# A change to a kernel

A Trainium2 kernel in Tile for eight cores. Each change is traced through the code before it is run; then its result is given, and at the end why.

## The inputs

From the reference program:

~~~python
kernel_name = 'mk_conv_preact_d1_conv_nchw512_a931c7'
_drawn_inputs = setup_float32
def setup_float32(seed: int = 0):
    np.random.seed(seed)
    _w = jnp.asarray
    def _rec_inputs():
        import jax
        import jax.numpy as jnp
        _gk = jax.random.key(0)
        x = -7.109e-05 + 0.9999 * jax.random.normal(jax.random.fold_in(_gk, 1), (8, 512, 128, 128), jnp.float32)
        return x
    x = _rec_inputs()
    def _L0_conv_setup():
        import jax, jax.numpy as jnp
        import numpy as np
        GROUPS = 32
        C = 512
        CG = C // GROUPS
        B, H, W = (8, 128, 128)
        EPS = 1e-05
        def _gn(x, w, b):
            m = jnp.mean(x, axis=(2, 3), keepdims=True)
            v = jnp.mean((x - m) ** 2, axis=(2, 3), keepdims=True)
            xn = (x - m) * jax.lax.rsqrt(v + EPS)
            return xn * w[None, :, None, None] + b[None, :, None, None]
        def _conv1x1(x, w, b):
            return jnp.einsum('nchw,oc->nohw', x, w) + b[None, :, None, None]
        key = jax.random.key(0)
        ks = jax.random.split(key, 12)
        s = lambda k, shape: jax.random.normal(k, shape, dtype=jnp.float32) * 0.05
        return {'x': jax.random.normal(ks[0], (B, C, H, W), dtype=jnp.float32), 'w_cc': s(ks[1], (CG, 2 * CG)), 'b_cc': s(ks[2], (CG,)), 'gn1_w': jnp.ones((CG,), jnp.float32), 'gn1_b': jnp.zeros((CG,), jnp.float32), 'w_s1': s(ks[3], (CG, CG)), 'b_s1': s(ks[4], (CG,)), 'w_ph': s(ks[5], (CG, CG)), 'b_ph': s(ks[6], (CG,)), 'w_pw': s(ks[7], (CG, CG)), 'b_pw': s(ks[8], (CG,)), 'w_s3': s(ks[9], (CG, CG, 3, 3)), 'b_s3': s(ks[10], (CG,)), 'gn2_w': jnp.ones((CG,), jnp.float32), 'gn2_b': jnp.zeros((CG,), jnp.float32)}
    _L0_conv_all = _L0_conv_setup()
    _L0_conv_in = {k: v for k, v in _L0_conv_all.items() if k in ('w_cc', 'b_cc', 'gn1_w', 'gn1_b', 'w_s1', 'b_s1', 'w_ph', 'b_ph', 'w_pw', 'b_pw', 'w_s3', 'b_s3', 'gn2_w', 'gn2_b', )}
    del _L0_conv_all
    return {
        "x": x,
        "L0_conv_w_cc": _L0_conv_in["w_cc"],
        "L0_conv_b_cc": _L0_conv_in["b_cc"],
        "L0_conv_gn1_w": _L0_conv_in["gn1_w"],
        "L0_conv_gn1_b": _L0_conv_in["gn1_b"],
        "L0_conv_w_s1": _L0_conv_in["w_s1"],
        "L0_conv_b_s1": _L0_conv_in["b_s1"],
        "L0_conv_w_ph": _L0_conv_in["w_ph"],
        "L0_conv_b_ph": _L0_conv_in["b_ph"],
        "L0_conv_w_pw": _L0_conv_in["w_pw"],
        "L0_conv_b_pw": _L0_conv_in["b_pw"],
        "L0_conv_w_s3": _L0_conv_in["w_s3"],
        "L0_conv_b_s3": _L0_conv_in["b_s3"],
        "L0_conv_gn2_w": _L0_conv_in["gn2_w"],
        "L0_conv_gn2_b": _L0_conv_in["gn2_b"],
    }
def setup_float32(seed=0):
    import zlib
    import numpy as np
    out = dict(_drawn_inputs(seed))
    spreads = {'L0_conv_gn1_w': (1.0, 0.2),
     'L0_conv_gn1_b': (0.0, 0.8),
     'L0_conv_gn2_w': (1.0, 0.6),
     'L0_conv_gn2_b': (0.0, 0.8)}
    factors = {'L0_conv_w_s1': 22.983,
     'L0_conv_b_s1': 8.0,
     'L0_conv_w_ph': 8.0,
     'L0_conv_b_ph': 8.0,
     'L0_conv_w_pw': 8.0,
     'L0_conv_b_pw': 8.0,
     'L0_conv_b_s3': 64.0}
    for name, (base, spread) in spreads.items():
        noise = np.random.default_rng([zlib.crc32(name.encode()), seed]).standard_normal(out[name].shape)
        drawn = base * np.exp(spread * noise) if base else spread * noise
        out[name] = jnp.asarray(drawn.astype(out[name].dtype))
    for name, factor in factors.items():
        out[name] = (out[name] * factor).astype(out[name].dtype)
    return out
def setup_inputs():
    return {k: jnp.asarray(v).astype(jnp.bfloat16) for k, v in setup_float32(0).items()}
~~~

## The kernel

This version passes the check below.

~~~python
import numpy as np
from concourse import mybir
import concourse.bass as bass
from concourse.replica_groups import get_dma_mask_from_physical, logical_to_physical_core_id
BF = mybir.dt.bfloat16
F32 = mybir.dt.float32
ALU = mybir.AluOpType
ACTF = mybir.ActivationFunctionType
AX = mybir.AxisListType
STEPS = 36
ROOT = 4
SPLIT = 2
SLOTS = 4
GROUPS = 256
NPIX = 16384
EPS = 1e-5
assert 7 * STEPS + ROOT == GROUPS
def input_shard_spec():
    return {}
def _low_bit(mask):
    return mask & -mask
def _tables():
    p = np.arange(128)
    rb, c = p // 16, p % 16
    same = (rb[:, None] == np.arange(8)[None, :]).astype(np.float32)
    dn = (rb[:, None] + 1 == np.arange(8)[None, :]).astype(np.float32)
    up = (rb[:, None] - 1 == np.arange(8)[None, :]).astype(np.float32)
    mask = np.concatenate([same, dn, up], 1)
    avg_all = np.full((128, 128), 1.0 / (128 * 2048), np.float32)
    avg_ch = (c[:, None] == c[None, :]).astype(np.float32) / 8.0
    rep = np.zeros((128, 128), np.float32)
    rep[:16] = (np.arange(16)[:, None] == c[None, :])
    return np.concatenate([mask, avg_all, avg_ch, rep], 1).astype(np.float32)
def kernel(tc, ins, outs):
    nc = tc.nc
    x, out = ins["x"], outs[0]
    xv = x[:, :, :, :].rearrange("b (g c) (s r q) w -> (b g) r c s (q w)", c=16, r=8, q=2)
    ov = out[:, :, :, :].rearrange("b (g c) (s r q) w -> (b g) r c s (q w)", c=16, r=8, q=2)
    pid_sp = nc.sync.partition_id()
    pid_act = nc.scalar.partition_id()
    order_dep = mybir.DependencyInfo(mybir.DependencyClass.NoSync, mybir.DependencyReason.DATA)
    sync_dep = mybir.DependencyInfo(mybir.DependencyClass.Sync, mybir.DependencyReason.DATA)
    tab = nc.inline_tensor(_tables(), "tab")
    from contextlib import ExitStack
    with ExitStack() as es:
        const = es.enter_context(tc.tile_pool(name="const", bufs=1))
        work = es.enter_context(tc.tile_pool(name="work", bufs=2))
        small = es.enter_context(tc.tile_pool(name="small", bufs=4))
        ypool = es.enter_context(tc.tile_pool(name="yp", bufs=3, space=bass.MemoryType.PSUM))
        ppool = es.enter_context(tc.tile_pool(name="pp", bufs=1, space=bass.MemoryType.PSUM))
        qpool = es.enter_context(tc.tile_pool(name="pq", bufs=1, space=bass.MemoryType.PSUM))
        NX = 7
        stores = []
        xts = [const.tile([128, 16, 128], BF, name=f"xt{i}") for i in range(NX)]
        def load(k):
            xt = xts[k % NX]
            src = xv[bass.ds((pid_act * STEPS + (ROOT - 1 - k + GROUPS)) % GROUPS, 1)]
            d = nc.scalar.dma_start(out=xt[:].rearrange("p (s q) w -> p s (q w)", q=2), in_=src.rearrange("g r c s f -> (g r) c s f"),
                                **({"cond": (pid_act != 0)} if k >= ROOT else {}))
            if stores:
                tc.add_manual_dep(d.ins, stores[-1].ins.name, order_dep, reason="a semaphore of the loads holds no store back")
        def flat(t):
            return t[:].rearrange("p h w -> p (h w)")
        def mat(ap):
            return ap.rearrange("p r o -> p (r o)")
        warmup = const.tile([128, 512], BF, name="warmup")
        nc.vector.memset(warmup[:], 0.0)
        for t in xts[ROOT:]:
            nc.vector.memset(t[:], 0.0)
        def param(n):
            return ins["L0_conv_" + n]
        wT = const.tile([16, 2, 16], BF, name="wT")
        w1 = const.tile([16, 16], BF, name="w1")
        nc.sync.dma_start(out=w1[:], in_=param("w_s1")[:, :])
        nc.sync.dma_start(out=wT[:, 0], in_=param("w_ph")[:, :].rearrange("o j -> j o"))
        nc.sync.dma_start(out=wT[:, 1], in_=param("w_pw")[:, :].rearrange("o j -> j o"))
        b1 = const.tile([16, 1], BF, name="b1")
        nc.gpsimd.dma_start(out=b1[:], in_=param("b_s1")[:].rearrange("(c o) -> c o", o=1))
        vb = const.tile([128, 5], BF, name="vb")
        for i, n in enumerate(["b_ph", "b_pw", "gn1_b", "gn2_w", "gn2_b"]):
            nc.gpsimd.dma_start(out=vb[:, i:i + 1], in_=param(n)[:].rearrange("(r c o) -> r c o", r=1, o=1).to_broadcast([8, 16, 1]))
        w3c = const.tile([16, 16, 9], BF, name="w3c")
        nc.sync.dma_start(out=w3c[:], in_=param("w_s3")[:, :, :, :].rearrange("o c a b -> c o (a b)"))
        T = const.tile([128, 24 + 3 * 128], F32, name="T")
        nc.sync.dma_start(out=T[:], in_=tab[:, :])
        mask, avg_all, avg_ch = T[:, 0:24], T[:, 24:152], T[:, 152:280]
        w3b = const.tile([128, 16, 9], BF, name="w3b")
        rep = const.tile([16, 128], BF, name="rep")
        mhalf = const.tile([128, 1], F32, name="mhalf")
        nc.vector.memset(mhalf[:], -0.5)
        epst = const.tile([128, 2], F32, name="epst")
        nc.vector.memset(epst[:, 0:1], 0.0)
        nc.vector.memset(epst[:, 1:2], EPS)
        warm = const.tile([128, 1], F32, name="warm")
        w1r = const.tile([16, 8, 16], BF, name="w1r")
        wTr = const.tile([16, 2, 8, 16], BF, name="wTr")
        comp = const.tile([128, 34], F32, name="comp")
        vec = const.tile([128, 5], F32, name="vec")
        whc = const.tile([128, 32], F32, name="whc")
        wh = const.tile([128, 8, 16], BF, name="wh")
        ww = const.tile([128, 8, 16], BF, name="ww")
        pb = const.tile([128, 2], F32, name="pb")
        cw = const.tile([128, 1], F32, name="cw")
        gn2w, gn2b = vec[:, 3:4], vec[:, 4:5]
        def gate_weights_mm():
            nc.vector.tensor_copy(w1r[:], w1[:].rearrange("k (r c) -> k r c", r=1).to_broadcast([16, 8, 16]))
            nc.vector.tensor_copy(wTr[:], wT[:].rearrange("k s (r o) -> k s r o", r=1).to_broadcast([16, 2, 8, 16]))
            pc = qpool.tile([128, 512], F32, name="pq")
            nc.tensor.matmul(pc[:, 0:32], mat(w1r[:]), wT[:].rearrange("k s o -> k (s o)"), start=True, stop=True)
            for s in range(2):
                nc.tensor.matmul(pc[:, 32 + s:33 + s], mat(wTr[:, s]), b1[:], start=True, stop=True)
            nc.vector.tensor_copy(rep[:], T[0:16, 280:408])
            nc.tensor.matmul(pc[:, 64:208], rep[:], w3c[:].rearrange("c o t -> c (o t)"), start=True, stop=True)
            return pc
        def gate_weights(pc):
            nc.vector.tensor_copy(comp[:], pc[:, 0:34])
            nc.vector.tensor_scalar(whc[:], comp[:, 0:32], 1.0 / 128, None, ALU.mult)
            nc.vector.tensor_copy(ww[:], whc[:, 16:32].rearrange("p (r o) -> p r o", r=1).to_broadcast([128, 8, 16]))
            same3 = mask[:, 0:8].rearrange("p (r o) -> p r o", o=1).to_broadcast([128, 8, 16])
            nc.vector.tensor_tensor(wh[:], whc[:, 0:16].rearrange("p (r o) -> p r o", r=1).to_broadcast([128, 8, 16]), same3, ALU.mult)
        def biases():
            nc.vector.tensor_copy(vec[:], vb[:])
            nc.vector.tensor_tensor(pb[:], comp[:, 32:34], vec[:, 0:2], ALU.add)
        def channel_weight():
            nc.scalar.activation(cw[:], vec[:, 2:3], ACTF.Sigmoid)
        wown = const.tile([128, 3, 8, 16], BF, name="wown")
        wadj = [const.tile([128, 3, 8, 16], BF, name=f"wadj{q}") for q in range(2)]
        wcor = [const.tile([128, 3, 2, 16], BF, name=f"wcor{q}") for q in range(2)]
        t1 = [const.tile([128, 3, 8, 16], BF, name=f"t1{q}") for q in range(2)]
        t2 = [const.tile([128, 3, 8, 16], BF, name=f"t2{q}") for q in range(2)]
        def taps(a, n):
            return w3b[:, :, 3 * a:3 * a + 3].rearrange("p (r o) b -> p b r o", r=1).to_broadcast([128, 3, n, 16])
        def band(i):
            return mask[:, 8 * i:8 * i + 8].rearrange("p (b r o) -> p b r o", b=1, o=1).to_broadcast([128, 3, 8, 16])
        def conv_weights(pc):
            nc.vector.tensor_copy(w3b[:].rearrange("p o t -> p (o t)"), pc[:, 64:208])
            nc.vector.tensor_tensor(wown[:], taps(1, 8), band(0), ALU.mult)
        def conv_weights_adjacent(eng, q):
            eng.tensor_tensor(t1[q][:], taps(2 - 2 * q, 8), band(0), ALU.mult)
            eng.tensor_tensor(t2[q][:], taps(2 * q, 8), band(1 + q), ALU.mult)
            eng.tensor_tensor(wadj[q][:], t1[q][:], t2[q][:], ALU.add)
            eng.memset(wcor[q][:], 0.0)
            eng.tensor_tensor(wcor[q][:, :, q:q + 1, :], taps(2 * q, 1),
                              mask[:, 7 - 7 * q:8 - 7 * q].rearrange("p (b r o) -> p b r o", b=1, r=1).to_broadcast([128, 3, 1, 16]), ALU.mult)
        def warm_pe(n):
            y = ypool.tile([128, 2, 4, 128], F32, name="y")
            for _ in range(n):
                nc.tensor.matmul(y[:, 0], warmup[:, 0:128], warmup[:], start=True, stop=True)
        NSX = 2
        sxs = [const.tile([128, 16, 132], BF, name=f"sx{i}") for i in range(NSX)]
        for t in sxs:
            nc.vector.memset(t[:, :, 0:2], 0.0)
            nc.vector.memset(t[:, :, 130:132], 0.0)
        slots = [[const.tile([128, 2048], BF, name=f"slot{i}_{r}") for r in range(7)] for i in range(SLOTS)]
        all_slots = [t[:] for s in slots for t in s]
        cc = es.enter_context(tc.collective(replica_groups=[list(range(8))], shared_outs=all_slots, sems=SLOTS * 8 + 1 + 7 * SPLIT))
        recv = [cc.sems[7 * i:7 * i + 7] for i in range(SLOTS)]
        cred = cc.sems[7 * SLOTS:8 * SLOTS]
        sig = cc.sems[8 * SLOTS]
        early = [cc.sems[8 * SLOTS + 1 + 7 * i:8 * SLOTS + 8 + 7 * i] for i in range(SPLIT)]
        def half(ap, h):
            return ap.rearrange("p (a b q) w -> p b a q w", b=2, q=2)[:, h]
        def fhalf(ap, h):
            return ap.rearrange("p (a b f) -> p b a f", a=4, b=2)[:, h]
        def block(ap, h):
            return ap[:, 1024 * h:1024 * h + 1024]
        def plane(ap, h, q):
            return ap.rearrange("p (a b q) w -> p b q a w", b=2, q=2)[:, h, q]
        def store(i, tile_ap, h=None):
            if h is None:
                dst, src = ov[i], tile_ap.rearrange("p (s f) -> p s f", s=8)
            else:
                dst, src = ov[i].rearrange("r c (a b) f -> r b c a f", b=2)[:, h], block(tile_ap, h).rearrange("p (a f) -> p a f", a=4)
            d = nc.sync.dma_start(out=dst, in_=src, cond=(pid_sp == 0))
            if len(stores) >= 4:
                tc.add_manual_dep(d.ins, stores[-4].ins.name, sync_dep, reason="keep the queues short for the signals")
            stores.append(d)
        class Group:
            def __init__(self, k):
                self.x = xts[k % NX]
        live = [Group(k) for k in range(STEPS)]
        def halve(k):
            g = live[k]
            g.h1 = work.tile([128, 16, 64], F32, name="h1", bufs=1)
            (nc.gpsimd if k else nc.vector).tensor_tensor(g.h1[:], g.x[:, :, 0:64], g.x[:, :, 64:128], ALU.add)
        def square(k):
            g = live[k]
            g.st = small.tile([128, 2], F32, name="st")
            junk = work.tile([128, 2048], BF, name="junk", bufs=1)
            nc.scalar.activation(junk[:], flat(g.x), ACTF.Square, accum_out=g.st[:, 1:2])
        def rowsum(k):
            g = live[k]
            g.rows = small.tile([128, 16], F32, name="rows")
            nc.vector.tensor_reduce(g.rows[:], g.h1[:], AX.X, ALU.add)
            nc.vector.tensor_reduce(g.st[:, 0:1], g.rows[:], AX.X, ALU.add)
        def stats_mm(k, pp):
            g = live[k]
            g.pp = pp
            nc.tensor.matmul(pp[:, 144:146], avg_all, g.st[:], start=True, stop=True)
        def stats_var(k):
            g = live[k]
            g.me = small.tile([128, 2], F32, name="me")
            nc.vector.tensor_tensor(g.me[:], g.pp[:, 144:146], epst[:], ALU.add)
            var = small.tile([128, 1], F32, name="var")
            nc.vector.scalar_tensor_tensor(var[:], g.me[:, 0:1], g.me[:, 0:1], g.me[:, 1:2], ALU.mult, ALU.subtract, reverse1=True)
            g.rs = small.tile([128, 1], F32, name="rs")
            nc.gpsimd.tensor_tensor(g.rs[:], var[:], mhalf[:], ALU.pow)
            g.m128 = small.tile([128, 1], F32, name="m128")
            nc.vector.tensor_scalar(g.m128[:], g.me[:, 0:1], 128.0, None, ALU.mult)
        def normalise(k):
            g = live[k]
            g.xn = work.tile([128, 16, 128], BF, name="xn")
            nc.vector.tensor_scalar(flat(g.xn), flat(g.x), g.me[:, 0:1], g.rs[:], ALU.subtract, ALU.mult)
        def normalise_rows(k):
            g = live[k]
            g.rowsn = small.tile([128, 16], BF, name="rowsn")
            nc.vector.tensor_scalar(g.rowsn[:], g.rows[:], g.m128[:], g.rs[:], ALU.subtract, ALU.mult)
        def gate_mm(k, pp):
            g = live[k]
            g.pg = pp
            for j in range(16):
                nc.tensor.matmul(pp[:, 0:128], mat(ww[:]), g.xn[:, j, :], start=(j == 0), stop=(j == 15))
            nc.tensor.matmul(pp[:, 128:144], mat(wh[:]), g.rowsn[:], start=True, stop=True)
        def gates(k):
            g = live[k]
            g.pw = small.tile([128, 128], BF, name="pw")
            nc.scalar.activation(g.pw[:], g.pg[:, 0:128], ACTF.Sigmoid, bias=pb[:, 1:2])
            g.ph = small.tile([128, 16, 2], BF, name="ph")
            nc.scalar.activation(g.ph[:], g.pg[:, 128:144].rearrange("p (h t) -> p h t", t=1).to_broadcast([128, 16, 2]),
                                 ACTF.Sigmoid, bias=pb[:, 0:1])
        def gate_w(k, h=None):
            g = live[k]
            if not h:
                g.sx1 = work.tile([128, 16, 128], BF, name="sx1", bufs=1)
            if h is None:
                nc.vector.tensor_tensor(g.sx1[:], g.xn[:], g.pw[:].rearrange("p (r w) -> p r w", r=1).to_broadcast([128, 16, 128]), ALU.mult)
            else:
                nc.vector.tensor_tensor(half(g.sx1[:], h), half(g.xn[:], h),
                                        g.pw[:].rearrange("p (a q w) -> p a q w", a=1, q=1).to_broadcast([128, 4, 2, 128]), ALU.mult)
        def gate_h(k, h=None):
            g = live[k]
            g.sx = sxs[k % NSX]
            for q in [slice(0, 16)] if h is None else [slice(2 * h + q, 16, 4) for q in range(2)]:
                n = 16 if h is None else 4
                nc.vector.tensor_tensor(g.sx[:, q, 2:130].rearrange("p h (w t) -> p h w t", t=2),
                                        g.sx1[:, q, :].rearrange("p h (w t) -> p h w t", t=2),
                                        g.ph[:, q, :].rearrange("p h (w t) -> p h w t", w=1).to_broadcast([128, n, 64, 2]), ALU.mult)
        def weigh(k):
            g = live[k]
            g.xc = work.tile([128, 16, 128], BF, name="xc")
            nc.scalar.activation(flat(g.xc), flat(g.xn), ACTF.Identity, scale=cw[:])
        def mains(k, h):
            g = live[k]
            if h == 0:
                g.y = []
                g.bst = small.tile([128, 4, 6], F32, name="bst")
            y = ypool.tile([128, 2, 4, 128], F32, name="y")
            g.y.append(y)
            for i in range(2):
                for q in range(2):
                    src, W = (plane(g.sx[:], h, 1 - q), wadj[q]) if i else (plane(g.sx[:], h, q), wown)
                    for b in range(3):
                        nc.tensor.matmul(y[:, q], mat(W[:, b]), src[:, :, 1 + b:129 + b], start=(i == 0 and b == 0), stop=(i == 1 and b == 2))
                        yield
        def corners(k, h):
            g = live[k]
            y = g.y[h]
            for b in range(3):
                for q in range(2):
                    src = plane(g.sx[:], 1 - h, 1 - q)
                    n = 4 if q != h else 3
                    o, i = (4 - n, 0) if q == 0 else (0, 4 - n)
                    K = slice(96, 128) if q == 0 else slice(0, 32)
                    M = slice(0, 32) if q == 0 else slice(96, 128)
                    nc.tensor.matmul(y[M, q, o:o + n, :], wcor[q][K, b].rearrange("p r o -> p (r o)"),
                                     src[K, i:i + n, 1 + b:129 + b], start=False, stop=True, skip_group_check=True)
        def conv_stats(k, h):
            g = live[k]
            for q in range(2):
                nc.vector.bn_stats(g.bst[:, 2 * h + q, :], g.y[h][:, q].rearrange("p s w -> p (s w)"))
        def conv_aggr(k):
            g = live[k]
            g.mv = small.tile([128, 2], F32, name="mv")
            nc.vector.bn_aggr(g.mv[:], g.bst[:].rearrange("p a b -> p (a b)"))
            nc.vector.scalar_tensor_tensor(g.mv[:, 1:2], g.mv[:, 0:1], g.mv[:, 0:1], g.mv[:, 1:2], ALU.mult, ALU.add)
        def conv_mm(k):
            g = live[k]
            g.pq = qpool.tile([128, 512], F32, name="pq")
            nc.tensor.matmul(g.pq[:, 0:2], avg_ch, g.mv[:], start=True, stop=True)
        def conv_scale(k):
            g = live[k]
            me2 = small.tile([128, 2], F32, name="me2")
            nc.vector.tensor_tensor(me2[:], g.pq[:, 0:2], epst[:], ALU.add)
            var2 = small.tile([128, 1], F32, name="var2")
            nc.vector.scalar_tensor_tensor(var2[:], me2[:, 0:1], me2[:, 0:1], me2[:, 1:2], ALU.mult, ALU.subtract, reverse1=True)
            rs2 = small.tile([128, 1], F32, name="rs2")
            nc.gpsimd.tensor_tensor(rs2[:], var2[:], mhalf[:], ALU.pow)
            g.me2, g.rs2 = me2, rs2
        def conv_shift(k):
            g = live[k]
            g.a2 = small.tile([128, 1], F32, name="a2")
            nc.vector.tensor_scalar(g.a2[:], g.rs2[:], gn2w, None, ALU.mult)
            g.b2 = small.tile([128, 1], F32, name="b2")
            nc.vector.scalar_tensor_tensor(g.b2[:], g.me2[:, 0:1], g.a2[:], gn2b, ALU.mult, ALU.subtract, reverse1=True)
        def spatial(k, h):
            g = live[k]
            if h == 0:
                g.s = work.tile([128, 16, 128], BF, name="s")
                g.res = work.tile([128, 2048], BF, name="res")
            nc.scalar.activation(half(g.s[:], h).rearrange("p a q w -> p q a w"), g.y[h][:], ACTF.Sigmoid, bias=g.b2[:], scale=g.a2[:])
        def product(k, h):
            g = live[k]
            nc.vector.tensor_tensor(fhalf(flat(g.s), h), fhalf(flat(g.s), h), fhalf(flat(g.xc), h), ALU.mult)
        def residual(k, h):
            g = live[k]
            out = fhalf(g.res[:], h) if k >= SPLIT else block(g.res[:], h).rearrange("p (a f) -> p a f", a=4)
            (nc.gpsimd if k >= SPLIT else nc.vector).tensor_tensor(out, fhalf(flat(g.s), h), fhalf(flat(g.x), h), ALU.add)
        def send(k, h=None):
            res = live[k].res
            sk = slots[k % SLOTS]
            sems = early[k] if h == 0 else recv[k % SLOTS]
            def part(t):
                return t[:] if h is None else block(t[:], h)
            for arm in tc.SwitchCoreId([mybir.EngineType.Pool], n=128):
                rank = arm.logical % 8
                root = arm.logical - rank
                rp = logical_to_physical_core_id(root)
                if rank:
                    if k >= SLOTS:
                        cc.wait_inc(cred[k % SLOTS], 1, block_collective=True)
                    cc.remote_dma(part(sk[rank - 1]), part(res), remote_sem=sems[rank - 1], pid=rp % 8,
                                  routing_id=arm.pa.rid, dma_engine_mask=get_dma_mask_from_physical(int(arm), rp))
                else:
                    peers = [logical_to_physical_core_id(root + r) for r in range(1, 8)]
                    if k == 0 and not h:
                        cc.wait_entry_barrier(synchronizes=all_slots)
                    if k > SLOTS:
                        cc.wait_inc(sig, 7, block_collective=True)
                    if k >= SLOTS:
                        for i, p in enumerate(peers):
                            cc.remote_sem_update(cred[k % SLOTS], pid=p % 8, routing_id=arm.pa.rid,
                                                 dma_engine_mask=_low_bit(get_dma_mask_from_physical(rp, p)),
                                                 release=[sk[i][:]], local_sem=sig)
                    if k == STEPS - 1:
                        cc.wait_inc(sig, 7, block_collective=True)
                    for i, p in enumerate(peers):
                        cc.wait_inc(sems[i], get_dma_mask_from_physical(p, rp).bit_count(), acquire=[part(sk[i])])
            if k < ROOT:
                store(ROOT - 1 - k, res[:], h)
            for r in range(7):
                store((r + 1) * STEPS + ROOT - 1 - k, sk[r][:], h)
        def step(k):
            def on(f, j, *args):
                if 0 <= j < STEPS:
                    f(j, *args)
            on(conv_stats, k - 1, 1)
            on(normalise_rows, k + 1)
            on(conv_aggr, k - 1)
            on(normalise, k + 1)
            on(weigh, k)
            on(square, k + 2)
            if k + NX - 3 < STEPS:
                load(k + NX - 3)
            m0 = mains(k, 0) if k < STEPS else iter(())
            for _ in range(8):
                next(m0, None)
            on(conv_mm, k - 1)
            for _ in m0:
                pass
            on(conv_scale, k - 1)
            on(rowsum, k + 2)
            on(conv_shift, k - 1)
            on(corners, k, 0)
            on(conv_stats, k, 0)
            pp = ppool.tile([128, 512], F32, name="pp") if k + 1 < STEPS else None
            on(gate_mm, k + 1, pp)
            on(stats_mm, k + 2, pp)
            on(spatial, k - 1, 0)
            on(gates, k + 1)
            on(spatial, k - 1, 1)
            on(halve, k + 3)
            on(product, k - 1, 0)
            if k <= SPLIT:
                on(residual, k - 1, 0)
                on(send, k - 1, 0)
                on(product, k - 1, 1)
                on(residual, k - 1, 1)
                on(send, k - 1, 1)
            on(stats_var, k + 2)
            on(gate_w, k + 1)
            if k > SPLIT:
                on(residual, k - 1, 0)
                on(product, k - 1, 1)
            on(gate_h, k + 1)
            if k < STEPS:
                for _ in mains(k, 1):
                    pass
            on(corners, k, 1)
            if k > SPLIT:
                on(residual, k - 1, 1)
                on(send, k - 1)
        def fill():
            load(0)
            load(1)
            nc.scalar.activation(warm[:], mhalf[:], ACTF.Sigmoid)
            warm_pe(12)
            halve(0)
            square(0)
            halve(1)
            load(2)
            square(1)
            pc = gate_weights_mm()
            warm_pe(4)
            rowsum(0)
            pp = ppool.tile([128, 512], F32, name="pp")
            stats_mm(0, pp)
            warm_pe(6)
            gate_weights(pc)
            stats_var(0)
            conv_weights(pc)
            conv_weights_adjacent(nc.gpsimd, 0)
            conv_weights_adjacent(nc.gpsimd, 1)
            normalise(0)
            normalise_rows(0)
            biases()
            pp = ppool.tile([128, 512], F32, name="pp")
            gate_mm(0, pp)
            load(3)
            gates(0)
            channel_weight()
            rowsum(1)
            stats_mm(1, pp)
            warm_pe(5)
            load(4)
            square(2)
            gate_w(0, 0)
            gate_h(0, 0)
            gate_w(0, 1)
            gate_h(0, 1)
            for _ in mains(0, 0):
                pass
            corners(0, 0)
            stats_var(1)
            normalise(1)
            normalise_rows(1)
            weigh(0)
            halve(2)
            m1 = mains(0, 1)
            for _ in range(6):
                next(m1)
            pp = ppool.tile([128, 512], F32, name="pp")
            gate_mm(1, pp)
            for _ in m1:
                pass
            conv_stats(0, 0)
            gates(1)
            rowsum(2)
            stats_mm(2, pp)
            corners(0, 1)
            gate_w(1)
            gate_h(1)
            stats_var(2)
            halve(3)
        E = mybir.EngineType
        with tc.manual_schedule(engines={E.PE, E.DVE, E.Activation, E.Pool}):
            fill()
            for k in range(1, STEPS + 1):
                step(k)
~~~

## The check

Each version is built for the chip and then run in the instruction-level simulator with its race detector on. The run must end, and the outputs must be finite and agree with the reference within bounds. A version can fail by a data race, a semaphore race, a deadlock, NaN or inf, wrong values, a read of memory that it has not written, or a refusal by the build. The simulator fills memory that was never written with NaN and refuses most reads of bytes that still belong to an earlier tile. Tile gives a tile its slot at its first write; tiles of one tag take their slots in the order in which the code first writes them, while other ready work may be reordered; a deadlock over slots is found when the kernel is built. The race detector takes semaphore waits and drains, with what follows from them, as order. Queue order serves between TensorE's matmuls and transposes, except in the row-tile case below; on another engine it does not order a compute instruction's write after an earlier compute instruction's read, whatever the distance. It also counts as data races, when nothing orders them, two engines on one PSUM bank and 32-partition quadrant, reads included; two matmuls from different row tiles of one tiling mode into one bank and quadrant; and two Pool instructions in which different Q7 cores both read or both write the same 16 partitions, the cores being counted from each operand's start partition. A wait on an engine's compute instruction covers its earlier compute instructions. Most reads of SBUF or PSUM bytes last written under another tensor's name are refused, padding included.

## Change 1, to the kernel above

~~~diff
--- before.py
+++ after.py
@@ -1,3 +1,4 @@
+import ml_dtypes
 import numpy as np
 from concourse import mybir
 import concourse.bass as bass
@@ -9,7 +10,7 @@
 AX = mybir.AxisListType
 STEPS = 36
 ROOT = 4
-SPLIT = 2
+SPLIT = 3
 SLOTS = 4
 GROUPS = 256
 NPIX = 16384
@@ -28,9 +29,8 @@
     mask = np.concatenate([same, dn, up], 1)
     avg_all = np.full((128, 128), 1.0 / (128 * 2048), np.float32)
     avg_ch = (c[:, None] == c[None, :]).astype(np.float32) / 8.0
-    rep = np.zeros((128, 128), np.float32)
-    rep[:16] = (np.arange(16)[:, None] == c[None, :])
-    return np.concatenate([mask, avg_all, avg_ch, rep], 1).astype(np.float32)
+    rep = (np.arange(16)[:, None] == c[None, :])
+    return mask, np.concatenate([avg_all, avg_ch], 1).astype(np.float32), rep.astype(ml_dtypes.bfloat16)
 def kernel(tc, ins, outs):
     nc = tc.nc
     x, out = ins["x"], outs[0]
@@ -40,7 +40,7 @@
     pid_act = nc.scalar.partition_id()
     order_dep = mybir.DependencyInfo(mybir.DependencyClass.NoSync, mybir.DependencyReason.DATA)
     sync_dep = mybir.DependencyInfo(mybir.DependencyClass.Sync, mybir.DependencyReason.DATA)
-    tab = nc.inline_tensor(_tables(), "tab")
+    tab_mask, tab_avg, tab_rep = [nc.inline_tensor(t, n) for t, n in zip(_tables(), ("tab_mask", "tab_avg", "tab_rep"))]
     from contextlib import ExitStack
     with ExitStack() as es:
         const = es.enter_context(tc.tile_pool(name="const", bufs=1))
@@ -49,14 +49,14 @@
         ypool = es.enter_context(tc.tile_pool(name="yp", bufs=3, space=bass.MemoryType.PSUM))
         ppool = es.enter_context(tc.tile_pool(name="pp", bufs=1, space=bass.MemoryType.PSUM))
         qpool = es.enter_context(tc.tile_pool(name="pq", bufs=1, space=bass.MemoryType.PSUM))
-        NX = 7
+        NX = 6
         stores = []
         xts = [const.tile([128, 16, 128], BF, name=f"xt{i}") for i in range(NX)]
         def load(k):
             xt = xts[k % NX]
             src = xv[bass.ds((pid_act * STEPS + (ROOT - 1 - k + GROUPS)) % GROUPS, 1)]
             d = nc.scalar.dma_start(out=xt[:].rearrange("p (s q) w -> p s (q w)", q=2), in_=src.rearrange("g r c s f -> (g r) c s f"),
-                                **({"cond": (pid_act != 0)} if k >= ROOT else {}))
+                                    **({"cond": (pid_act != 0)} if k >= NX else {}))
             if stores:
                 tc.add_manual_dep(d.ins, stores[-1].ins.name, order_dep, reason="a semaphore of the loads holds no store back")
         def flat(t):
@@ -65,27 +65,28 @@
             return ap.rearrange("p r o -> p (r o)")
         warmup = const.tile([128, 512], BF, name="warmup")
         nc.vector.memset(warmup[:], 0.0)
-        for t in xts[ROOT:]:
-            nc.vector.memset(t[:], 0.0)
         def param(n):
             return ins["L0_conv_" + n]
         wT = const.tile([16, 2, 16], BF, name="wT")
         w1 = const.tile([16, 16], BF, name="w1")
+        rep = const.tile([16, 128], BF, name="rep")
+        w3c = const.tile([16, 16, 9], BF, name="w3c")
+        mask = const.tile([128, 24], F32, name="mask")
+        avg = const.tile([128, 256], F32, name="avg")
+        nc.sync.dma_start(out=rep[:], in_=tab_rep[:, :])
+        nc.sync.dma_start(out=w3c[:], in_=param("w_s3")[:, :, :, :].rearrange("o c a b -> c o (a b)"))
+        nc.sync.dma_start(out=mask[:], in_=tab_mask[:, :])
         nc.sync.dma_start(out=w1[:], in_=param("w_s1")[:, :])
         nc.sync.dma_start(out=wT[:, 0], in_=param("w_ph")[:, :].rearrange("o j -> j o"))
         nc.sync.dma_start(out=wT[:, 1], in_=param("w_pw")[:, :].rearrange("o j -> j o"))
+        nc.sync.dma_start(out=avg[:], in_=tab_avg[:, :])
+        avg_all, avg_ch = avg[:, 0:128], avg[:, 128:256]
         b1 = const.tile([16, 1], BF, name="b1")
         nc.gpsimd.dma_start(out=b1[:], in_=param("b_s1")[:].rearrange("(c o) -> c o", o=1))
         vb = const.tile([128, 5], BF, name="vb")
         for i, n in enumerate(["b_ph", "b_pw", "gn1_b", "gn2_w", "gn2_b"]):
             nc.gpsimd.dma_start(out=vb[:, i:i + 1], in_=param(n)[:].rearrange("(r c o) -> r c o", r=1, o=1).to_broadcast([8, 16, 1]))
-        w3c = const.tile([16, 16, 9], BF, name="w3c")
-        nc.sync.dma_start(out=w3c[:], in_=param("w_s3")[:, :, :, :].rearrange("o c a b -> c o (a b)"))
-        T = const.tile([128, 24 + 3 * 128], F32, name="T")
-        nc.sync.dma_start(out=T[:], in_=tab[:, :])
-        mask, avg_all, avg_ch = T[:, 0:24], T[:, 24:152], T[:, 152:280]
         w3b = const.tile([128, 16, 9], BF, name="w3b")
-        rep = const.tile([16, 128], BF, name="rep")
         mhalf = const.tile([128, 1], F32, name="mhalf")
         nc.vector.memset(mhalf[:], -0.5)
         epst = const.tile([128, 2], F32, name="epst")
@@ -102,16 +103,15 @@
         pb = const.tile([128, 2], F32, name="pb")
         cw = const.tile([128, 1], F32, name="cw")
         gn2w, gn2b = vec[:, 3:4], vec[:, 4:5]
-        def gate_weights_mm():
+        def conv_weights_mm(pc):
+            nc.tensor.matmul(pc[:, 64:208], rep[:], w3c[:].rearrange("c o t -> c (o t)"), start=True, stop=True)
+        def gate_weights_repeat():
             nc.vector.tensor_copy(w1r[:], w1[:].rearrange("k (r c) -> k r c", r=1).to_broadcast([16, 8, 16]))
             nc.vector.tensor_copy(wTr[:], wT[:].rearrange("k s (r o) -> k s r o", r=1).to_broadcast([16, 2, 8, 16]))
-            pc = qpool.tile([128, 512], F32, name="pq")
+        def gate_weights_mm(pc):
             nc.tensor.matmul(pc[:, 0:32], mat(w1r[:]), wT[:].rearrange("k s o -> k (s o)"), start=True, stop=True)
             for s in range(2):
                 nc.tensor.matmul(pc[:, 32 + s:33 + s], mat(wTr[:, s]), b1[:], start=True, stop=True)
-            nc.vector.tensor_copy(rep[:], T[0:16, 280:408])
-            nc.tensor.matmul(pc[:, 64:208], rep[:], w3c[:].rearrange("c o t -> c (o t)"), start=True, stop=True)
-            return pc
         def gate_weights(pc):
             nc.vector.tensor_copy(comp[:], pc[:, 0:34])
             nc.vector.tensor_scalar(whc[:], comp[:, 0:32], 1.0 / 128, None, ALU.mult)
@@ -178,29 +178,36 @@
         class Group:
             def __init__(self, k):
                 self.x = xts[k % NX]
+                self.n = 64
+                self.c = 144 + 2 * (k % 2)
         live = [Group(k) for k in range(STEPS)]
         def halve(k):
             g = live[k]
-            g.h1 = work.tile([128, 16, 64], F32, name="h1", bufs=1)
-            (nc.gpsimd if k else nc.vector).tensor_tensor(g.h1[:], g.x[:, :, 0:64], g.x[:, :, 64:128], ALU.add)
+            g.h1 = work.tile([128, 16, 64], F32, name="h1", bufs=2)
+            (nc.gpsimd if k > 1 else nc.vector).tensor_tensor(g.h1[:], g.x[:, :, 0:64], g.x[:, :, 64:128], ALU.add)
         def square(k):
             g = live[k]
             g.st = small.tile([128, 2], F32, name="st")
             junk = work.tile([128, 2048], BF, name="junk", bufs=1)
             nc.scalar.activation(junk[:], flat(g.x), ACTF.Square, accum_out=g.st[:, 1:2])
+        def fold(k, levels):
+            g = live[k]
+            for _ in range(levels):
+                g.n //= 2
+                nc.gpsimd.tensor_tensor(g.h1[:, :, 0:g.n], g.h1[:, :, 0:g.n], g.h1[:, :, g.n:2 * g.n], ALU.add)
         def rowsum(k):
             g = live[k]
             g.rows = small.tile([128, 16], F32, name="rows")
-            nc.vector.tensor_reduce(g.rows[:], g.h1[:], AX.X, ALU.add)
+            nc.vector.tensor_reduce(g.rows[:], g.h1[:, :, 0:g.n], AX.X, ALU.add)
             nc.vector.tensor_reduce(g.st[:, 0:1], g.rows[:], AX.X, ALU.add)
         def stats_mm(k, pp):
             g = live[k]
             g.pp = pp
-            nc.tensor.matmul(pp[:, 144:146], avg_all, g.st[:], start=True, stop=True)
+            nc.tensor.matmul(pp[:, g.c:g.c + 2], avg_all, g.st[:], start=True, stop=True)
         def stats_var(k):
             g = live[k]
             g.me = small.tile([128, 2], F32, name="me")
-            nc.vector.tensor_tensor(g.me[:], g.pp[:, 144:146], epst[:], ALU.add)
+            nc.vector.tensor_tensor(g.me[:], g.pp[:, g.c:g.c + 2], epst[:], ALU.add)
             var = small.tile([128, 1], F32, name="var")
             nc.vector.scalar_tensor_tensor(var[:], g.me[:, 0:1], g.me[:, 0:1], g.me[:, 1:2], ALU.mult, ALU.subtract, reverse1=True)
             g.rs = small.tile([128, 1], F32, name="rs")
@@ -313,8 +320,8 @@
             nc.vector.tensor_tensor(fhalf(flat(g.s), h), fhalf(flat(g.s), h), fhalf(flat(g.xc), h), ALU.mult)
         def residual(k, h):
             g = live[k]
-            out = fhalf(g.res[:], h) if k >= SPLIT else block(g.res[:], h).rearrange("p (a f) -> p a f", a=4)
-            (nc.gpsimd if k >= SPLIT else nc.vector).tensor_tensor(out, fhalf(flat(g.s), h), fhalf(flat(g.x), h), ALU.add)
+            dst = fhalf(g.res[:], h) if k >= SPLIT else block(g.res[:], h).rearrange("p (a f) -> p a f", a=4)
+            (nc.gpsimd if k >= 2 or h else nc.vector).tensor_tensor(dst, fhalf(flat(g.s), h), fhalf(flat(g.x), h), ALU.add)
         def send(k, h=None):
             res = live[k].res
             sk = slots[k % SLOTS]
@@ -345,22 +352,25 @@
                         cc.wait_inc(sig, 7, block_collective=True)
                     for i, p in enumerate(peers):
                         cc.wait_inc(sems[i], get_dma_mask_from_physical(p, rp).bit_count(), acquire=[part(sk[i])])
-            if k < ROOT:
-                store(ROOT - 1 - k, res[:], h)
+            own = k < ROOT and (ROOT - 1 - k, res[:], h)
+            if own and k < SPLIT:
+                store(*own)
             for r in range(7):
                 store((r + 1) * STEPS + ROOT - 1 - k, sk[r][:], h)
+            if own and k >= SPLIT:
+                store(*own)
         def step(k):
             def on(f, j, *args):
                 if 0 <= j < STEPS:
                     f(j, *args)
+            early = k == 2
+            split = k <= SPLIT
             on(conv_stats, k - 1, 1)
             on(normalise_rows, k + 1)
             on(conv_aggr, k - 1)
             on(normalise, k + 1)
             on(weigh, k)
             on(square, k + 2)
-            if k + NX - 3 < STEPS:
-                load(k + NX - 3)
             m0 = mains(k, 0) if k < STEPS else iter(())
             for _ in range(8):
                 next(m0, None)
@@ -370,99 +380,153 @@
             on(conv_scale, k - 1)
             on(rowsum, k + 2)
             on(conv_shift, k - 1)
+            on(halve, k + 3)
             on(corners, k, 0)
-            on(conv_stats, k, 0)
+            if not early:
+                on(conv_stats, k, 0)
             pp = ppool.tile([128, 512], F32, name="pp") if k + 1 < STEPS else None
             on(gate_mm, k + 1, pp)
             on(stats_mm, k + 2, pp)
             on(spatial, k - 1, 0)
             on(gates, k + 1)
             on(spatial, k - 1, 1)
-            on(halve, k + 3)
+            if k + 4 < STEPS:
+                load(k + 4)
             on(product, k - 1, 0)
-            if k <= SPLIT:
-                on(residual, k - 1, 0)
+            on(residual, k - 1, 0)
+            if split:
                 on(send, k - 1, 0)
-                on(product, k - 1, 1)
-                on(residual, k - 1, 1)
-                on(send, k - 1, 1)
+            if early:
+                on(conv_stats, k, 0)
+                on(gate_w, k + 1)
+                on(gate_h, k + 1)
             on(stats_var, k + 2)
-            on(gate_w, k + 1)
-            if k > SPLIT:
-                on(residual, k - 1, 0)
-                on(product, k - 1, 1)
-            on(gate_h, k + 1)
+            if not early:
+                on(gate_w, k + 1)
+            on(product, k - 1, 1)
+            on(residual, k - 1, 1)
+            if not early:
+                on(gate_h, k + 1)
+            on(send, k - 1, *((1,) if split else ()))
             if k < STEPS:
                 for _ in mains(k, 1):
                     pass
             on(corners, k, 1)
-            if k > SPLIT:
-                on(residual, k - 1, 1)
-                on(send, k - 1)
         def fill():
             load(0)
+            nc.scalar.activation(warm[:], mhalf[:], ACTF.Sigmoid)
             load(1)
-            nc.scalar.activation(warm[:], mhalf[:], ACTF.Sigmoid)
-            warm_pe(12)
+            pc = qpool.tile([128, 512], F32, name="pq")
+            warm_pe(5)
+            conv_weights_mm(pc)
+            conv_weights(pc)
+            conv_weights_adjacent(nc.gpsimd, 0)
+            warm_pe(11)
             halve(0)
             square(0)
-            halve(1)
             load(2)
-            square(1)
-            pc = gate_weights_mm()
-            warm_pe(4)
             rowsum(0)
+            gate_weights_repeat()
             pp = ppool.tile([128, 512], F32, name="pp")
             stats_mm(0, pp)
+            gate_weights_mm(pc)
             warm_pe(6)
+            stats_var(0)
             gate_weights(pc)
-            stats_var(0)
-            conv_weights(pc)
-            conv_weights_adjacent(nc.gpsimd, 0)
             conv_weights_adjacent(nc.gpsimd, 1)
             normalise(0)
             normalise_rows(0)
             biases()
+            square(1)
+            load(3)
+            load(4)
             pp = ppool.tile([128, 512], F32, name="pp")
             gate_mm(0, pp)
-            load(3)
+            halve(1)
             gates(0)
             channel_weight()
+            warm_pe(6)
+            gate_w(0, 0)
+            gate_h(0, 0)
+            weigh(0)
+            m0 = mains(0, 0)
+            for _ in range(8):
+                next(m0)
             rowsum(1)
             stats_mm(1, pp)
-            warm_pe(5)
-            load(4)
-            square(2)
-            gate_w(0, 0)
-            gate_h(0, 0)
+            for _ in m0:
+                pass
             gate_w(0, 1)
             gate_h(0, 1)
-            for _ in mains(0, 0):
-                pass
+            halve(2)
+            stats_var(1)
+            fold(2, 3)
+            halve(3)
+            fold(3, 3)
+            square(2)
+            load(5)
             corners(0, 0)
-            stats_var(1)
+            m1 = mains(0, 1)
+            for _ in range(4):
+                next(m1)
             normalise(1)
             normalise_rows(1)
-            weigh(0)
-            halve(2)
-            m1 = mains(0, 1)
-            for _ in range(6):
-                next(m1)
+            weigh(1)
+            conv_stats(0, 0)
+            rowsum(2)
             pp = ppool.tile([128, 512], F32, name="pp")
             gate_mm(1, pp)
+            for _ in range(2):
+                next(m1)
+            stats_mm(2, pp)
             for _ in m1:
                 pass
-            conv_stats(0, 0)
+            corners(0, 1)
+            stats_var(2)
             gates(1)
-            rowsum(2)
-            stats_mm(2, pp)
-            corners(0, 1)
             gate_w(1)
-            gate_h(1)
-            stats_var(2)
-            halve(3)
+            gate_h(1, 0)
+            square(3)
+        def first_step():
+            conv_stats(0, 1)
+            conv_aggr(0)
+            gate_h(1, 1)
+            m0 = mains(1, 0)
+            for _ in range(6):
+                next(m0)
+            conv_mm(0)
+            for _ in m0:
+                pass
+            conv_scale(0)
+            normalise(2)
+            normalise_rows(2)
+            conv_shift(0)
+            rowsum(3)
+            halve(4)
+            corners(1, 0)
+            spatial(0, 0)
+            spatial(0, 1)
+            pp = ppool.tile([128, 512], F32, name="pp")
+            gate_mm(2, pp)
+            stats_mm(3, pp)
+            gates(2)
+            product(0, 0)
+            residual(0, 0)
+            stats_var(3)
+            send(0, 0)
+            gate_w(2)
+            gate_h(2)
+            product(0, 1)
+            fold(4, 3)
+            residual(0, 1)
+            send(0, 1)
+            conv_stats(1, 0)
+            for _ in mains(1, 1):
+                pass
+            corners(1, 1)
         E = mybir.EngineType
         with tc.manual_schedule(engines={E.PE, E.DVE, E.Activation, E.Pool}):
             fill()
-            for k in range(1, STEPS + 1):
+            first_step()
+            for k in range(2, STEPS + 1):
                 step(k)
~~~

### Trace

1. The hunks in order.
   - `SPLIT` 2→3: `early` semaphores, `send`, `residual`, `store`.
   - `_tables` gives three arrays, one of them bf16; `T` becomes `mask`, `avg` and a DMA-filled `rep`.
   - `NX` 7→6; the load condition becomes `k >= NX`; the memset of `xts[ROOT:]` goes.
   - `gate_weights_mm` is split in three, with `pc` passed in.
   - `h1` goes to `bufs=2`; `halve(1)` moves to DVE; `fold` is new on Pool; the statistics columns become `g.c` = 144 or 146.
   - `residual` changes engine by `k >= 2 or h`; the own store moves after the slot stores for k = 3.
   - `step` is reordered, `load(k + 4)` comes later, `fill` is rewritten, and `first_step` replaces `step(1)`.

2. Does core 0 read an unwritten x tile now that the memset is gone? Loads 0 to 5 carry no `cond`, since `k >= NX` fails for them, and they fill `xts[0]` to `xts[5]` on every core. Core 0's indices for k = 4 and 5 are (3-4+256)%256 = 255 and 254, in bounds. From k = 6 core 0 skips the load and recomputes on stale finite x. Its own results are stored only for `k < ROOT`, so k = 4 and above are never seen. Closed by the unconditional first six loads.

3. Does a load overwrite x still needed with six tiles? `load(k + 4)` in step k writes slot (k+4)%6 = (k-2)%6. The last reader of group k-2 is `residual(k-2, 1)`, traced in step k-1. Step 2: load 6 goes to slot 0, and `residual(0, 1)` is in `first_step`. Step 17: load 21 goes to slot 3, group 15, finished in step 16. Step 31: load 35 is the last. The wait points backward, so Tile can emit it. Readers come after the loads: `halve(5)` in step 2 follows `load(5)` in `fill`; `halve(k+3)` in step k follows the load of step k-1; `square(k+2)` follows step k-2. The order-only edge to `stores[-1]` names a store of `send(k-2)`, already traced.

4. Constant tables. `mask` is [128, 24] fp32, `avg` is [128, 256] fp32, and `rep` is 16×128 bf16 with the same 0/1 pattern that the old copy made from `T[0:16, 280:408]`. The slices `avg[:, 0:128]` and `avg[:, 128:256]` match the concatenation order. Each tile has one DMA writer under its own name, traced before every use. bf16 holds 0 and 1 exactly.

5. The `pc` bank. `conv_weights_mm` writes 64:208, DVE copies that to `w3b`, and later `gate_weights_mm` writes 0:34 with `start=True`. Does that start damage anything? The Trainium skill's PSUM page says it clears status bits over the bank, not data, and no group is left open there. A PE write against the DVE read of the same bank would collide, but both belong to one tile, whose same-bank accesses by two engines Tile serializes. All three kinds of matmul have K = 16 from partition 0, hence one row tile. `conv_mm(0)` takes the sole `pq` slot after `conv_weights` and `gate_weights` have read `pc`.

6. The sole `pp` slot.
   - First tile: `stats_mm(0)`, read by `stats_var(0)`.
   - Second: `gate_mm(0)`, `gates(0)`, `stats_mm(1)` at 146:148, `stats_var(1)`.
   - Third, first written by `gate_mm(1)` after `stats_var(1)`: `stats_mm(2)`, `stats_var(2)`, `gates(1)`, all in `fill`.
   - Fourth, in `first_step`: `gate_mm(2)`, `stats_mm(3)` at 146, `gates(2)`, `stats_var(3)`.
   - Step 2 opens the next after those.

   Writer and reader use the same `g.c`, set once. In step 35 `pp` is None, and groups 36 and 37 are filtered by `on`. No slot cycle.

7. The y slots, three of two banks. `y(1,0)` takes the slot of the last warm-up tile. `y(1,1)` takes the slot of `y(0,0)`, whose `conv_stats(0,0)` and `spatial(0,0)` precede `mains(1, 1)`. `y(2,0)` follows `spatial(0,1)`. `y(2,1)` follows `spatial(1,0)` in step 2 and `conv_stats(1,0)` in `first_step`. In step 2 the delayed `conv_stats(2,0)` is still before step 3's `conv_aggr(2)`. `conv_aggr(0)` has all four parts: half 0 in `fill`, half 1 at the head of `first_step`. PSUM stays at 6+1+1 banks.

8. `h1` and `fold`. `halve(2)` needs h1(0), read by `rowsum(0)`; `halve(3)` needs h1(1), read by `rowsum(1)` earlier; `halve(4)` needs h1(2), read by `rowsum(2)` in `fill`; `halve(5)` follows `rowsum(3)`. `fold(k, 3)` takes n from 64 to 32, 16 and 8, adding columns n:2n onto 0:n, with the output equal to the first input. It precedes `rowsum(k)` for k = 2, 3 and 4, so `h1[:, :, 0:g.n]` reduces 8 partial sums. Do consecutive Pool instructions need a barrier between cores? The GPSIMD page says core k serves partitions 16k to 16k+15; every operand starts at partition 0, so each core reads only its own partitions, and Tile adds the dependency besides. fp32 SBUF operands are legal there.

9. Other slots.
   - `xn` (two): `normalise(2)` follows `weigh(0)` and `gate_w(0,1)`; `normalise(3)` follows `weigh(1)`, now in `fill`, and `gate_w(1)`.
   - `xc`: `weigh(2)` in step 2 follows `product(0,1)`.
   - `sx1` (one): `gate_w(2)` follows `gate_h(1,1)`; `gate_w(3)` follows `gate_h(2)`.
   - Padded tiles: `gate_h(2)` writes `sxs[0]` after `corners(0,1)`; `gate_h(3)` writes `sxs[1]` after `corners(1,1)`.

   Does `mains(1,0)` read a half not yet written? Both `gate_h(1,0)` and `gate_h(1,1)` precede it, and `corners(1,0)` as well. `mains(0,0)` runs after `gate_h(0,0)` only, and `plane(..., 0, q)` names rows 4a+q, the rows written; `corners(0,0)` follows `gate_h(0,1)`.

10. Is anything of `step(1)` lost? `weigh(1)`, `square(3)` and `load(5)` are in `fill`; the rest is in `first_step`, `stats_var(3)` and `halve(4)` included. Step 2's `square(4)`, `rowsum(4)` and `normalise(3)` find their inputs: h1(4) folded, me(3) and rows(3) made.

11. Split sends. `send` is split for k = 0 and 1 and, in step 3, k = 2 (`split = k <= SPLIT`). The list has 32+1+21 = 54 semaphores, and `early[2]` is 47:54. Half 0 counts on `early[k]`, half 1 on `recv[k]`, so no two transfers in flight share one. `recv[2]` is next used by k = 6, behind `cred`. The local `early = k == 2` in `step` does not reach `send`, which closes over the list in `kernel`. `residual(2, h)` writes `block` layout since 2 < SPLIT, matching `part` and `store` with h; `residual(3)` writes the natural layout and is sent whole. Pool handles `residual(0,1)` and `residual(1,1)` on SBUF operands.

12. Can Pool on the root deadlock? It waits in `send(0,0)` before `residual(0,1)`. Other ranks wait for credit only for `k >= SLOTS`, and the root grants it before waiting for that k. The own store of k = 3 sits behind seven slot stores whose data have arrived; `residual(5)` waits for it to release the `res` slot, and none of those stores depends on `residual(5)`. No cycle.

13. Space: h1 adds 4096 bytes, one x tile fewer gives back 4096, and 1632 becomes 96 + 1024. It shrinks by 512 bytes.

14. Weighed up, no fault was met. The riskiest new access is `load(k + 4)` into the tile of group k-2 with one x tile fewer, closed by `residual(k-2, 1)` standing in step k-1. Second is the third split send, closed by the 7 × SPLIT semaphores and the `block` layout for k < SPLIT. What remains open is builder limits on the semaphore count and the bf16 inline table. The forecast is a pass.

Verdict before the run: it passes the check (chance of passing: 87 in 100).

### Result

The version passed the check.

## Why change 1 passed

A near version deadlocked:

~~~text
concourse.bass_interp.DeadlockException: Deadlock detected!
Tile pp_976 (needed by I-977, InstMatmult from kernel.py::221) is waiting for a slot of tag 'pp' (without tag= or offset=, a tile's tag is its name) of pool 'pp' (bufs=1); all of that tag's slots are held by pp_382.
If the tiles on a line above must be live at the same time, raise bufs= for their tag or give some of them another tag.
Core 0, ins I-978, InstMatmult from kernel.py::221 deadlocked waiting for instruction I-977, InstMatmult from kernel.py::221 to start in instruction I-978
[cut]
~~~

From that version to this one (the hunks that bear on the fault; 5 others are left out):

~~~diff
--- before.py
+++ after.py
@@ -188,17 +191,22 @@
             junk = work.tile([128, 2048], BF, name="junk", bufs=1)
             nc.scalar.activation(junk[:], flat(g.x), ACTF.Square, accum_out=g.st[:, 1:2])
+        def fold(k, levels):
+            g = live[k]
+            for _ in range(levels):
+                g.n //= 2
+                nc.gpsimd.tensor_tensor(g.h1[:, :, 0:g.n], g.h1[:, :, 0:g.n], g.h1[:, :, g.n:2 * g.n], ALU.add)
         def rowsum(k):
             g = live[k]
             g.rows = small.tile([128, 16], F32, name="rows")
-            nc.vector.tensor_reduce(g.rows[:], g.h1[:], AX.X, ALU.add)
+            nc.vector.tensor_reduce(g.rows[:], g.h1[:, :, 0:g.n], AX.X, ALU.add)
             nc.vector.tensor_reduce(g.st[:, 0:1], g.rows[:], AX.X, ALU.add)
         def stats_mm(k, pp):
             g = live[k]
             g.pp = pp
-            nc.tensor.matmul(pp[:, 144:146], avg_all, g.st[:], start=True, stop=True)
+            nc.tensor.matmul(pp[:, g.c:g.c + 2], avg_all, g.st[:], start=True, stop=True)
         def stats_var(k):
             g = live[k]
             g.me = small.tile([128, 2], F32, name="me")
-            nc.vector.tensor_tensor(g.me[:], g.pp[:, 144:146], epst[:], ALU.add)
+            nc.vector.tensor_tensor(g.me[:], g.pp[:, g.c:g.c + 2], epst[:], ALU.add)
             var = small.tile([128, 1], F32, name="var")
             nc.vector.scalar_tensor_tensor(var[:], g.me[:, 0:1], g.me[:, 0:1], g.me[:, 1:2], ALU.mult, ALU.subtract, reverse1=True)
@@ -356,47 +364,49 @@
                 if 0 <= j < STEPS:
                     f(j, *args)
+            early = k == 2
+            split = k <= SPLIT
             on(conv_stats, k - 1, 1)
-            if k > 2:
-                on(normalise_rows, k + 1)
+            on(normalise_rows, k + 1)
             on(conv_aggr, k - 1)
+            on(normalise, k + 1)
             on(weigh, k)
             on(square, k + 2)
-            if NX <= k + NX - 3 < STEPS:
-                load(k + NX - 3)
             m0 = mains(k, 0) if k < STEPS else iter(())
-            for i in range(12):
-                if i == 4 and k == 2:
-                    stats_mm(3, live[2].pp)
-                if i == 6:
-                    on(conv_mm, k - 1)
+            for _ in range(8):
                 next(m0, None)
-            next(m0, None)
+            on(conv_mm, k - 1)
+            for _ in m0:
+                pass
             on(conv_scale, k - 1)
-            if k == 2:
-                stats_var(3)
-            on(normalise, k + 1)
-            if k == 2:
-                normalise_rows(3)
+            on(rowsum, k + 2)
             on(conv_shift, k - 1)
-            on(rowsum, k + 2)
+            on(halve, k + 3)
             on(corners, k, 0)
-            on(spatial, k - 1, 0)
-            on(spatial, k - 1, 1)
-            on(product, k - 1, 0)
-            on(residual, k - 1, 0)
-            if k <= SPLIT:
-                on(send, k - 1, 0)
-            on(conv_stats, k, 0)
+            if not early:
+                on(conv_stats, k, 0)
             pp = ppool.tile([128, 512], F32, name="pp") if k + 1 < STEPS else None
             on(gate_mm, k + 1, pp)
             on(stats_mm, k + 2, pp)
+            on(spatial, k - 1, 0)
             on(gates, k + 1)
+            on(spatial, k - 1, 1)
+            if k + 4 < STEPS:
+                load(k + 4)
+            on(product, k - 1, 0)
+            on(residual, k - 1, 0)
+            if split:
+                on(send, k - 1, 0)
+            if early:
+                on(conv_stats, k, 0)
+                on(gate_w, k + 1)
+                on(gate_h, k + 1)
+            on(stats_var, k + 2)
+            if not early:
+                on(gate_w, k + 1)
             on(product, k - 1, 1)
             on(residual, k - 1, 1)
-            on(gate_w, k + 1)
-            on(stats_var, k + 2)
-            on(gate_h, k + 1)
-            on(send, k - 1, *((1,) if k <= SPLIT else ()))
-            on(halve, k + 3)
+            if not early:
+                on(gate_h, k + 1)
+            on(send, k - 1, *((1,) if split else ()))
             if k < STEPS:
                 for _ in mains(k, 1):
@@ -461,53 +474,59 @@
             weigh(1)
             conv_stats(0, 0)
+            rowsum(2)
             pp = ppool.tile([128, 512], F32, name="pp")
             gate_mm(1, pp)
+            for _ in range(2):
+                next(m1)
+            stats_mm(2, pp)
             for _ in m1:
                 pass
             corners(0, 1)
-            rowsum(2)
+            stats_var(2)
             gates(1)
             gate_w(1)
-            halve(3)
+            gate_h(1, 0)
             square(3)
-            return pp
-        def first_step(pp):
+        def first_step():
             conv_stats(0, 1)
             conv_aggr(0)
+            gate_h(1, 1)
+            m0 = mains(1, 0)
+            for _ in range(6):
+                next(m0)
             conv_mm(0)
-            stats_mm(2, pp)
-            gate_h(1, 0)
+            for _ in m0:
+                pass
             conv_scale(0)
-            stats_var(2)
-            gate_h(1, 1)
-            conv_shift(0)
-            for _ in mains(1, 0):
-                pass
             normalise(2)
             normalise_rows(2)
+            conv_shift(0)
+            rowsum(3)
+            halve(4)
+            corners(1, 0)
             spatial(0, 0)
             spatial(0, 1)
-            corners(1, 0)
-            for h in range(2):
-                product(0, h)
-                residual(0, h)
-                store(ROOT - 1, live[0].res[:], h)
-            halve(4)
-            for h in range(2):
-                send(0, h)
-            conv_stats(1, 0)
             pp = ppool.tile([128, 512], F32, name="pp")
             gate_mm(2, pp)
+            stats_mm(3, pp)
             gates(2)
+            product(0, 0)
+            residual(0, 0)
+            stats_var(3)
+            send(0, 0)
+            gate_w(2)
+            gate_h(2)
+            product(0, 1)
+            fold(4, 3)
+            residual(0, 1)
+            send(0, 1)
+            conv_stats(1, 0)
             for _ in mains(1, 1):
                 pass
-            gate_w(2)
-            gate_h(2)
-            rowsum(3)
             corners(1, 1)
         E = mybir.EngineType
         with tc.manual_schedule(engines={E.PE, E.DVE, E.Activation, E.Pool}):
-            first_step(fill())
+            fill()
+            first_step()
             for k in range(2, STEPS + 1):
                 step(k)
-ONLY=list(range(4+7*10))
~~~

The tag `pp` has one buffer and the TensorE order is fixed, so each tile's last write by TensorE must be traced before the next tile's first write. That is where the reordered statistics could most easily break it.

In the near version `first_step(pp)` ran `stats_mm(2, pp)` on the tile handed over by `fill`, and `stats_mm` stores it with `g.pp = pp`. It then opened a new tile and wrote it with `gate_mm(2, pp)`. Step 2 went back with `stats_mm(3, live[2].pp)` and `stats_var(3)`: `live[2].pp` is still the older tile, since `gate_mm` sets only `g.pg`. The new tile waits for the older one, whose last write, `stats_mm(3, live[2].pp)`, stands behind `gate_mm(2, pp)` in the fixed TensorE order; `stats_var(3)` reads that write and comes later still.

The message names the tag, `bufs=1`, `pp_976` waiting in a matmul and `pp_382` holding the slot. The message names no function, but counted on from the hunk at line 188, line 221 is the matmul in the loop of `gate_mm`, and I-978 from the same line is the next one of that loop. The first `gate_mm` whose predecessor tile is used again later is `gate_mm(2, pp)`, so `pp_382` is the last tile of `fill`.

The passing version finishes `stats_mm(2, pp)` and `stats_var(2)` inside `fill`, and `first_step` puts `stats_mm(3, pp)` into the same new tile as `gate_mm(2, pp)`. The deciding rule is that a slot is freed only after every access of the tile that holds it. The message shows the slot held, and the check's text says that a tile takes its slot at its first write.

On a chip. No chip run of this version is shown, and a pass in the simulator leaves that open.

The trace in hindsight. Step 6 decided it: it lists the four `pp` tiles in order and ends each one's readers before the next first write.

Step 12 leans on a guess: "It waits in send(0,0)". The printed `cc.wait_inc` calls for k = 0 lack `block_collective`, so they hold no engine; what `wait_entry_barrier` does to Pool is not printed. The cycle is still absent, as the blocking waits on `cred` start at k = 4 and those on `sig` at k = 5. The same step's "seven slot stores whose data have arrived" falls with the guess: such a `cc.wait_inc` only declares the count, and it is each slot store, as a later read of `sk[r]`, that waits for it. The own store of k = 3 may therefore stand behind stores still waiting for data, which is harmless because the peers' sends of k = 3 need no credit.

The recount agrees: 32+1+21 = 54 semaphores, 6+1+1 banks, and 1632-96-1024 = 512 bytes saved. The doubts left in step 14, the semaphore count and the bf16 inline table, are settled for build and simulator.

To carry over. When statistics for a later group share a one-buffer PSUM tag with another matmul, list every tile of the tag and check that no stored handle, such as `live[k].pp`, is used after the next tile's first write.
